# A change to a kernel

A Trainium2 kernel in Tile for eight cores. Each change is traced through the code before it is run; then its result is given, and at the end why.

## The inputs

From the reference program:

~~~python
kernel_name = 'mk_hybrid_d1_jaxref_r8_ff60ff'
~~~

The reference program's inputs, by name, type and shape, before any split over the cores:

~~~text
L0_attn_a_x: bfloat16 [8, 256, 256]
L0_attn_a_q_a_w: bfloat16 [192, 256]
L0_attn_a_q_b_w: bfloat16 [2048, 192]
L0_attn_a_kv_a_w: bfloat16 [128, 256]
L0_attn_a_kv_b_w: bfloat16 [3072, 64]
L0_attn_a_o_w: bfloat16 [256, 2048]
L0_attn_b_wq: bfloat16 [256, 16, 128]
L0_attn_b_wk: bfloat16 [256, 16, 128]
L0_attn_b_wv: bfloat16 [256, 16, 128]
L0_attn_b_wo: bfloat16 [16, 128, 256]
L0_ffn_Wg: bfloat16 [8, 256, 256]
L0_ffn_Wu: bfloat16 [8, 256, 256]
L0_ffn_Wd: bfloat16 [8, 256, 256]
L0_ffn_Wr: bfloat16 [256, 8]
L0_ffn_temperature: bfloat16 [1]
~~~

## The kernel

This version passes the check below. Lines that stand in the diff are not repeated here, as marked.

~~~python
import numpy as np
import ml_dtypes
from concourse import mybir
import concourse.bass as bass
F = mybir.dt.float32
B = mybir.dt.bfloat16
A = mybir.ActivationFunctionType
O = mybir.AluOpType
X = mybir.AxisListType.X
BF = ml_dtypes.bfloat16
CENTER = 1.0 / np.e
LOWER = 0.5 - np.log(4.0 / 3.0)
def input_shard_spec():
    return {"L0_attn_a_x": (("core_a", "core_b", "hbm"), None, None)}
def _consts():
    ident = np.eye(128, dtype=np.float32)
    perm = np.zeros((128, 384), np.float32)
    for j in range(64):
        perm[j, j] = perm[j, 64 + j] = 1.0
        perm[64 + j, 128 + j] = perm[64 + j, 192 + j] = 1.0
    for i in range(32):
        for base in (256, 320):
            perm[64 + 2 * i + 1, base + 2 * i] = -1.0
            perm[64 + 2 * i, base + 2 * i + 1] = 1.0
    t = np.arange(256, dtype=np.float32)[None, :]
    tha = (1.0 / 10000.0 ** (np.arange(0, 64, 2, dtype=np.float32) / 64)).astype(np.float32)
    anga = tha[(np.arange(128) % 64) // 2][:, None] * t
    thb = np.power(np.float32(10000.0), -np.arange(64, dtype=np.float32) / 64)
    angb = thb[np.arange(128) % 64][:, None] * t
    c0 = np.concatenate([ident, perm], 1).astype(BF)
    c1 = np.concatenate([np.cos(anga), np.sin(anga), np.cos(angb), np.sin(angb), -np.sin(angb)], 1).astype(BF)
    return c0, c1
def kernel(tc, ins, outs):
    nc = tc.nc
    V, S, G, T = nc.vector, nc.scalar, nc.gpsimd, nc.tensor
    out = outs[0]
    c0, c1 = _consts()
# ... lines 38 to 44 stand in the diff
        nc.sync.dma_start(out=x0[:], in_=ins["L0_attn_a_x"][0].rearrange("(t p) e -> p t e", p=128))
        C0 = wp.tile([128, 512], B, name="C0")
        nc.scalar.dma_start(out=C0[:], in_=c0d[:, :])
        kva = wp.tile([128, 256], B, name="kva")
        nc.sync.dma_start(out=kva[:], in_=ins["L0_attn_a_kv_a_w"][:, :])
        qa = wp.tile([96, 2, 256], B, name="qa")
        nc.sync.dma_start(out=qa[:], in_=ins["L0_attn_a_q_a_w"].rearrange("(t p) e -> p t e", p=96))
        qb = wp.tile([128, 16, 192], B, name="qb")
        kvb = ins["L0_attn_a_kv_b_w"].rearrange("(h j) c -> j h c", j=192)
        kvbk = wp.tile([64, 16, 64], B, name="kvbk")
        nc.scalar.dma_start(out=kvbk[:], in_=kvb[0:64])
        qbv = ins["L0_attn_a_q_b_w"].rearrange("(h p) r -> p h r", p=128)
        for g in range(2):
            nc.sync.dma_start(out=qb[:, g * 8:(g + 1) * 8, :], in_=qbv[:, g * 8:(g + 1) * 8, :])
        C1 = wp.tile([128, 5, 256], B, name="C1")
        nc.scalar.dma_start(out=C1[:], in_=c1d[:, :].rearrange("p (a t) -> p a t", a=5))
        kvbv = wp.tile([128, 16, 64], B, name="kvbv")
        nc.sync.dma_start(out=kvbv[:], in_=kvb[64:192])
        ow = wp.tile([128, 2, 2048], B, name="ow")
        nc.sync.dma_start(out=ow[:], in_=ins["L0_attn_a_o_w"].rearrange("(c p) f -> p c f", p=128))
        wr = wp.tile([128, 2, 8], B, name="wr")
        nc.sync.dma_start(out=wr[:], in_=ins["L0_ffn_Wr"].rearrange("(c p) e -> p c e", p=128))
        tmp_t = wp.tile([128, 1], B, name="tmp_t")
        nc.sync.dma_start(out=tmp_t[:], in_=ins["L0_ffn_temperature"][None, :].to_broadcast([128, 1]))
        wg = wp.tile([128, 2, 8, 256], B, name="wg")
        wu = wp.tile([128, 2, 8, 256], B, name="wu")
        wd = wp.tile([128, 2, 8, 256], B, name="wd")
        for e0 in (0, 4):
            for wt, nm in ((wg, "L0_ffn_Wg"), (wu, "L0_ffn_Wu"), (wd, "L0_ffn_Wd")):
                for c in range(2):
                    nc.sync.dma_start(out=wt[:, c, e0:e0 + 4, :],
                                      in_=ins[nm][e0:e0 + 4].rearrange("e (c p) f -> c p e f", p=128)[c])
        wq = wp.tile([128, 2, 16, 128], B, name="wq")
        wk_ = wp.tile([128, 2, 16, 128], B, name="wk")
        wv = wp.tile([128, 2, 2048], B, name="wv")
        wo = wp.tile([128, 16, 256], B, name="wo")
        nc.sync.dma_start(out=wq[:], in_=ins["L0_attn_b_wq"].rearrange("(c p) h d -> p c h d", p=128))
        nc.sync.dma_start(out=wk_[:], in_=ins["L0_attn_b_wk"].rearrange("(c p) h d -> p c h d", p=128))
        nc.sync.dma_start(out=wv[:], in_=ins["L0_attn_b_wv"].rearrange("(c p) h d -> p c (h d)", p=128))
        nc.sync.dma_start(out=wo[:], in_=ins["L0_attn_b_wo"].rearrange("h p m -> p h m"))
        ident = C0[:, 0:128]
# ... lines 86 to 99 stand in the diff
                eng = "sv"[ncopy[0] % 2]
                ncopy[0] += 1
            if eng == "s":
# ... lines 103 to 125 stand in the diff
            for t in range(2):
                T.transpose(pt[:, c, t * 96:(t + 1) * 96], qa[:, t, c * 128:(c + 1) * 128], ident[0:96, 0:96])
        copy(qaT[:, :, 0:192], pt[:, :, 0:192])
        copy(qaT[:, :, 192:256], pt[:, :, 128:192])
        kw = wp.tile([128, 2, 384], B, name="kw")
        for c in range(2):
            pk = ps([128, 384])
            T.matmul(pk[:], lhsT=kva[:, c * 128:(c + 1) * 128], rhs=perm, start=True, stop=True)
            copy(kw[:, c, :], pk[:])
        w2c = wp.tile([128, 16, 64], B, name="w2c")
        w2r = wp.tile([128, 16, 64], B, name="w2r")
        w2b = wp.tile([128, 16, 64], B, name="w2b")
        for g in range(2):
            pa, pb, pc, pd = ps([128, 8, 64]), ps([128, 8, 64]), ps([128, 8, 64]), ps([128, 8, 64])
            for j in range(8):
                h = g * 8 + j
                T.matmul(pa[:, j, :], lhsT=qb[0:64, h, 0:128], rhs=kvbk[:, h, :], start=True, stop=True)
                T.matmul(pb[:, j, :], lhsT=qb[64:128, h, 0:128], rhs=ident[64:128, 64:128], start=True, stop=True)
            for j in range(8):
                h = g * 8 + j
                T.matmul(pc[0:64, j, :], lhsT=qb[0:64, h, 128:192], rhs=kvbk[:, h, :], start=True, stop=True)
                T.matmul(pd[64:128, j, :], lhsT=qb[64:128, h, 128:192], rhs=ident[64:128, 64:128], start=True, stop=True)
            sl = slice(g * 8, g * 8 + 8)
            copy(w2c[:, sl, :], pa[:])
            copy(w2r[:, sl, :], pb[:])
            copy(w2b[0:64, sl, :], pc[0:64])
# ... lines 152 to 390 stand in the diff
~~~

## The check

Each version is built for the chip and then run in the instruction-level simulator with its race detector on. The run must end, and the outputs must be finite and agree with the reference within bounds. A version can fail by a data race, a semaphore race, a deadlock, NaN or inf, wrong values, a read of memory that it has not written, or a refusal by the build. The simulator fills memory that was never written with NaN and refuses most reads of bytes that still belong to an earlier tile. Tile gives a tile its slot at its first write; tiles of one tag take their slots in the order in which the code first writes them, while other ready work may be reordered; a deadlock over slots is found when the kernel is built.

## Change 1, to the kernel above

~~~diff
--- before.py
+++ after.py
@@ -38,7 +38,7 @@
     c0d = nc.inline_tensor(c0, name="const_perm")
     c1d = nc.inline_tensor(c1, name="const_rope")
     with tc.sbuf_pool(name="wts", bufs=1) as wp, tc.sbuf_pool(name="acts", bufs=1) as ap_, \
-            tc.sbuf_pool(name="work", bufs=6) as wk, tc.sbuf_pool(name="work2", bufs=2) as w2p, tc.psum_pool(name="ps", bufs=8) as pp:
+            tc.sbuf_pool(name="work", bufs=4) as wk, tc.sbuf_pool(name="work2", bufs=2) as w2p, tc.sbuf_pool(name="small", bufs=4) as sm, tc.psum_pool(name="ps", bufs=8) as pp:
         def ps(shape, dt=F):
             return pp.tile(shape, dt, tag="ps", name="ps")
         x0 = ap_.tile([128, 2, 256], B, name="x0")
@@ -86,14 +86,24 @@
         perm = C0[:, 128:512]
         cosa, sina, cosb = C1[:, 0, :], C1[:, 1, :], C1[:, 2, :]
         sinpm = C1[:, 3:5, :]
+        wr32 = wp.tile([128, 2, 8], F, name="wr32")
+        V.tensor_copy(wr32[:], wr[:])
+        id32 = wp.tile([128, 128], F, name="id32")
+        V.tensor_copy(id32[:], ident)
+        m8c = []
+        for i_ in range(2):
+            m8c.append(wp.tile([128, 8], F, name=f"m8c{i_}"))
+            V.memset(m8c[i_][:], -2.0)
+        cbias = wp.tile([128, 1], F, name="cbias")
+        V.memset(cbias[:], 0.5 - CENTER)
         mhalf = wp.tile([128, 2], F, name="mhalf")
         V.memset(mhalf[:], -0.5)
-        ebase = wp.tile([128, 2, 8], F, name="ebase")
-        V.memset(ebase[:], float(np.e))
         rtmp = wp.tile([128, 1], F, name="rtmp")
         V.reciprocal(rtmp[:], tmp_t[:])
         hrtmp = wp.tile([128, 1], F, name="hrtmp")
         V.tensor_scalar(hrtmp[:], rtmp[:], 0.5, None, op0=O.mult)
+        msched = tc.manual_schedule(engines={mybir.EngineType.PE})
+        msched.__enter__()
         ncopy = [0]
         def copy(o, i, eng=None):
             if eng is None:
@@ -103,23 +113,26 @@
                 S.copy(o, i)
             else:
                 V.tensor_copy(o, i)
-        def ln_T(x):
-            xn = w2p.tile([128, 2, 256], B, name="xn", tag="xn")
-            st = wk.tile([128, 2, 6], F, name="st", tag="st")
-            mv = wk.tile([128, 2, 2], F, name="mv", tag="mv")
-            rs = wk.tile([128, 2], F, name="rs", tag="rs")
-            xnT = w2p.tile([128, 2, 256], B, name="xnT", tag="xnT")
-            pt = ps([128, 2, 256], B)
-            for t in range(2):
-                V.bn_stats(st[:, t, :], x[:, t, :])
-                V.bn_aggr(mv[:, t, :], st[:, t, :])
-                G.tensor_scalar(rs[:, t:t + 1], mv[:, t, 1:2], 1e-5, None, op0=O.add)
-                G.tensor_tensor(rs[:, t:t + 1], rs[:, t:t + 1], mhalf[:, 0:1], op=O.pow)
-                V.tensor_scalar(xn[:, t, :], x[:, t, :], mv[:, t, 0:1], rs[:, t:t + 1], op0=O.subtract, op1=O.mult)
-                for c in range(2):
-                    T.transpose(pt[:, c, t * 128:(t + 1) * 128], xn[:, t, c * 128:(c + 1) * 128], ident)
-            V.tensor_copy(xnT[:], pt[:])
-            return xnT
+        def bc(ap, n):
+            return ap.unsqueeze(1).to_broadcast([128, n, ap.shape[-1]])
+        def ln(xt, dt, tag):
+            st = sm.tile([128, 6], F, name="st", tag="st")
+            mv = sm.tile([128, 2], F, name="mv", tag="mv")
+            rs = sm.tile([128, 1], F, name="rs", tag="rs")
+            xn = w2p.tile([128, 256], dt, name="xn", tag=tag)
+            V.bn_stats(st[:], xt)
+            V.bn_aggr(mv[:], st[:])
+            V.tensor_scalar(rs[:], mv[:, 1:2], 1e-5, None, op0=O.add)
+            G.tensor_tensor(rs[:], rs[:], mhalf[:, 0:1], op=O.pow)
+            V.tensor_scalar(xn[:], xt, mv[:, 0:1], rs[:], op0=O.subtract, op1=O.mult)
+            return xn
+        def lnT(xn, xnT, x32=None):
+            pt = ps([128, 2, 128], xn.dtype)
+            for c in range(2):
+                T.transpose(pt[:, c, :], xn[:, c * 128:(c + 1) * 128], ident if x32 is None else id32[:])
+            S.copy(xnT, pt[:])
+            if x32 is not None:
+                V.tensor_copy(x32, pt[:])
         qaT = wp.tile([128, 2, 256], B, name="qaT")
         pt = ps([128, 2, 256], B)
         for c in range(2):
@@ -152,239 +165,307 @@
             copy(w2b[64:128, sl, :], pd[64:128])
         owT = wp.tile([128, 16, 256], B, name="owT")
         wvo = wp.tile([128, 8, 256], B, name="wvo")
-        def prep_wvo():
-            for g in range(4):
-                po = ps([128, 4, 256], B)
-                for j in range(4):
-                    h = g * 4 + j
-                    for c in range(2):
-                        T.transpose(po[:, j, c * 128:(c + 1) * 128], ow[:, c, h * 128:(h + 1) * 128], ident)
-                copy(owT[:, g * 4:(g + 1) * 4, :], po[:])
-            for g in range(4):
-                pw = ps([128, 2, 256])
-                for j in range(2):
-                    h = 4 * g + 2 * j
-                    T.matmul(pw[0:64, j, :], lhsT=kvbv[:, h, :], rhs=owT[:, h, :], start=True, stop=True)
-                    T.matmul(pw[64:128, j, :], lhsT=kvbv[:, h + 1, :], rhs=owT[:, h + 1, :], start=True, stop=True)
-                copy(wvo[:, 2 * g:2 * g + 2, :], pw[:])
-        def attn_a(x, xo):
-            xnT = ln_T(x)
-            kc = ap_.tile([128, 256], B, name="kc")
-            k1 = ap_.tile([128, 256], B, name="k1")
-            k2 = ap_.tile([128, 256], B, name="k2")
-            cv = ap_.tile([128, 2, 65], B, name="cv")
-            pkk = ps([128, 2, 256])
-            pkc = ps([128, 512])
-            for m in range(2):
+        def prep_owT(g):
+            po = ps([128, 4, 256], B)
+            for j in range(4):
+                h = g * 4 + j
                 for c in range(2):
-                    T.matmul(pkk[:, m, :], lhsT=kw[:, c, (m + 1) * 128:(m + 2) * 128], rhs=xnT[:, c, :], start=c == 0, stop=c == 1)
-            for c in range(2):
-                T.matmul(pkc[:, 0:256], lhsT=kw[:, c, 0:128], rhs=xnT[:, c, :], start=c == 0, stop=c == 1)
-            for t in range(2):
-                for c in range(2):
-                    T.matmul(pkc[:, 256 + t * 64:256 + (t + 1) * 64], lhsT=xnT[:, c, t * 128:(t + 1) * 128], rhs=kw[:, c, 0:64], start=c == 0, stop=c == 1)
-            xq = ap_.tile([128, 2, 256], B, name="xq")
-            pq = ps([128, 2, 256])
-            for m in range(2):
-                for c in range(2):
-                    T.matmul(pq[:, m, :], lhsT=qaT[:, c, m * 128:(m + 1) * 128], rhs=xnT[:, c, :], start=c == 0, stop=c == 1)
-            S.copy(xq[:], pq[:])
-            S.copy(kc[:], pkc[:, 0:256])
-            S.copy(cv[:, :, 0:64], pkc[:, 256:384].rearrange("p (t c) -> p t c", t=2))
-            G.memset(cv[:, :, 64:65], 1.0)
-            kt_ = w2p.tile([128, 4, 256], B, name="kt", tag="kt")
-            V.tensor_tensor(kt_[:, 0:2, :], pkk[:], cosa.unsqueeze(1).to_broadcast([128, 2, 256]), op=O.mult)
-            V.tensor_tensor(kt_[:, 2:4, :], pkk[:], sina.unsqueeze(1).to_broadcast([128, 2, 256]), op=O.mult)
-            V.tensor_tensor(k1[:], kt_[:, 0, :], kt_[:, 3, :], op=O.add)
-            V.tensor_tensor(k2[:], kt_[:, 2, :], kt_[:, 1, :], op=O.subtract)
-            on = ap_.tile([128, 2, 16, 64], B, name="on_a", tag="on")
-            oT = ap_.tile([128, 8, 256], B, name="oT_a", tag="oT")
-            den = ap_.tile([128, 2, 16], F, name="den_a")
-            for i in range(4):
-                pc, pr = ps([128, 2, 256]), ps([128, 2, 256])
-                for j in range(2):
-                    p = 2 * i + j
-                    T.matmul(pc[:, j, :], lhsT=w2c[:, 2 * p:2 * p + 2, :], rhs=xq[:, 0, :], start=True, stop=False)
-                    T.matmul(pr[:, j, :], lhsT=w2r[:, 2 * p:2 * p + 2, :], rhs=xq[:, 0, :], start=True, stop=False)
-                    T.matmul(pc[:, j, :], lhsT=w2b[0:64, 2 * p:2 * p + 2, :], rhs=xq[0:64, 1, :], start=False, stop=True)
-                    T.matmul(pr[:, j, :], lhsT=w2b[64:128, 2 * p:2 * p + 2, :], rhs=xq[64:128, 1, :], start=False, stop=True)
-                qc = wk.tile([128, 2, 256], B, name="qc", tag="t1")
-                q1 = wk.tile([128, 2, 256], B, name="q1", tag="t2")
-                q2 = wk.tile([128, 2, 256], B, name="q2", tag="t3")
-                S.copy(qc[:], pc[:])
-                V.tensor_tensor(q1[:], pr[:], cosa.unsqueeze(1).to_broadcast([128, 2, 256]), op=O.mult)
-                V.tensor_tensor(q2[:], pr[:], sina.unsqueeze(1).to_broadcast([128, 2, 256]), op=O.mult)
-                for j in range(2):
-                    p = 2 * i + j
-                    sc = [ps([128, 2, 256]), ps([128, 2, 256])]
-                    pt = [wk.tile([128, 2, 256], B, name="pta", tag="t4") for _ in range(2)]
-                    for k in range(2):
-                        for n, (kk, qq) in enumerate(((kc, qc), (k1, q1), (k2, q2))):
-                            for h in range(2):
-                                r = slice(64 * h, 64 * h + 64)
-                                T.matmul(sc[h][:, k, :], lhsT=kk[r, k * 128:(k + 1) * 128], rhs=qq[r, j, :], start=n == 0, stop=n == 2)
-                    po = ps([128, 2, 2, 65])
+                    T.transpose(po[:, j, c * 128:(c + 1) * 128], ow[:, c, h * 128:(h + 1) * 128], ident)
+            V.tensor_copy(owT[:, g * 4:(g + 1) * 4, :], po[:])
+        def prep_wvo(g):
+            pw = ps([128, 2, 256])
+            for j in range(2):
+                h = 4 * g + 2 * j
+                T.matmul(pw[0:64, j, :], lhsT=kvbv[:, h, :], rhs=owT[:, h, :], start=True, stop=True)
+                T.matmul(pw[64:128, j, :], lhsT=kvbv[:, h + 1, :], rhs=owT[:, h + 1, :], start=True, stop=True)
+            V.tensor_copy(wvo[:, 2 * g:2 * g + 2, :], pw[:])
+        def route(x32, t):
+            z = ps([128, 8])
+            for c in range(2):
+                T.matmul(z[:], lhsT=x32[:, c, :], rhs=wr32[:, c, :], start=c == 0, stop=c == 1)
+            def tl(nm, n=8):
+                return sm.tile([128, n], F, name=nm, tag="r_" + nm)
+            th, nd, m1, w0, mx, mr, fb, se, w = [tl(n) for n in ("th", "nd", "m1", "w0", "mx", "mr", "fb", "se", "w")]
+            tt = tl("tt", 16)
+            ws, ne, S1 = [tl(n, 1) for n in ("ws", "ne", "S1")]
+            S.activation(th[:], z[:], A.Tanh, scale=hrtmp[:])
+            S.activation(nd[:], th[:], A.Abs, scale=0.5, bias=cbias[:])
+            S.activation(tt[:, 0:8], nd[:], A.Tanh, scale=5.0)
+            S.activation(tt[:, 8:16], nd[:], A.Tanh, scale=0.5 / 0.3)
+            V.tensor_scalar(m1[:], th[:], 2.0 * LOWER - 1.0, None, op0=O.is_ge)
+            V.scalar_tensor_tensor(m1[:], th[:], 0.0, m1[:], op0=O.is_le, op1=O.mult)
+            V.tensor_scalar(tt[:], tt[:], 1.0, 0.5, op0=O.add, op1=O.mult)
+            V.reciprocal(tt[:], tt[:])
+            V.scalar_tensor_tensor(w0[:], tt[:, 0:8], 1.0, m1[:], op0=O.subtract, op1=O.mult, accum_out=ws[:])
+            V.max(mx[:], tt[:, 8:16])
+            V.tensor_copy(m8c[t][:, 0:2], mx[:, 0:2])
+            V.match_replace(out=mr[:], in_to_replace=m8c[t][:], in_values=tt[:, 8:16], imm_value=1.0)
+            V.tensor_tensor(fb[:], tt[:, 8:16], mr[:], op=O.subtract)
+            V.tensor_scalar(ne[:], ws[:], 1e-8, None, op0=O.is_lt)
+            V.scalar_tensor_tensor(se[:], fb[:], ne[:], w0[:], op0=O.mult, op1=O.add, accum_out=S1[:])
+            V.tensor_scalar(S1[:], S1[:], 1e-8, None, op0=O.max)
+            V.reciprocal(S1[:], S1[:])
+            V.tensor_scalar(w[:], se[:], S1[:], None, op0=O.mult)
+            return w
+        def ffn_pre(xt, t):
+            xn = ln(xt, F, "xn32")
+            xnT = w2p.tile([128, 2, 128], B, name="xnT", tag="xnTf")
+            x32 = w2p.tile([128, 2, 128], F, name="x32", tag="x32")
+            def pe():
+                lnT(xn, xnT[:], x32[:])
+                return xnT, route(x32, t)
+            return pe
+        def ffn(pre, xs, xo, mid):
+            N, LAG = 16, 3
+            st = {}
+            hs = {}
+            acc = [None, None]
+            for n in range(N + LAG):
+                mid(n)
+                if n < N:
+                    t, e = divmod(n, 8)
+                    if e == 0:
+                        st[t] = pre[t]()
+                    xnT, w = st[t]
+                    pg = ps([128, 2, 2, 128])
+                    for i, wt in enumerate((wg, wu)):
+                        for f in range(2):
+                            for c in range(2):
+                                T.matmul(pg[:, i, f, :], lhsT=wt[:, c, e, f * 128:(f + 1) * 128], rhs=xnT[:, c, :], start=c == 0, stop=c == 1)
+                    sg = wk.tile([128, 2, 128], B, name="sg", tag="t1")
+                    hT = wk.tile([128, 2, 128], B, name="hT", tag="t2")
+                    S.activation(sg[:], pg[:, 0], A.Silu)
+                    V.tensor_tensor(hT[:], pg[:, 1], sg[:], op=O.mult)
+                    hs[n] = hT
+                if n >= LAG:
+                    m = n - LAG
+                    t, e = divmod(m, 8)
+                    hT, w = hs.pop(m), st[t][1]
+                    po = ps([128, 256])
+                    for f in range(2):
+                        T.matmul(po[:], lhsT=hT[:, f, :], rhs=wd[:, f, e, :], start=f == 0, stop=f == 1)
+                    src = xs[t] if e == 0 else acc[t][:]
+                    acc[t] = xo[t] if e == 7 else w2p.tile([128, 256], F, name="acc", tag=f"acc{t}")
+                    if e % 2 == 1:
+                        V.scalar_tensor_tensor(acc[t][:], po[:], w[:, e:e + 1], src, op0=O.mult, op1=O.add)
+                    else:
+                        es = w2p.tile([128, 256], F, name="es", tag="es")
+                        S.activation(es[:], po[:], A.Copy, scale=w[:, e:e + 1])
+                        G.tensor_tensor(acc[t][:], es[:], src, op=O.add)
+        x0f = x0
+        xnTa = ap_.tile([128, 2, 256], B, name="xnTa")
+        for t in range(2):
+            xn = ln(x0[:, t, :], B, "xnb")
+            lnT(xn, xnTa[:, :, t * 128:(t + 1) * 128])
+        kc = ap_.tile([128, 256], B, name="kc")
+        k1 = ap_.tile([128, 256], B, name="k1")
+        k2 = ap_.tile([128, 256], B, name="k2")
+        cv = ap_.tile([128, 2, 65], B, name="cv")
+        G.memset(cv[:, :, 64:65], 1.0)
+        pq = ps([128, 2, 256])
+        for m in range(2):
+            for c in range(2):
+                T.matmul(pq[:, m, :], lhsT=qaT[:, c, m * 128:(m + 1) * 128], rhs=xnTa[:, c, :], start=c == 0, stop=c == 1)
+        pkk = ps([128, 2, 256])
+        pkc = ps([128, 512])
+        for m in range(2):
+            for c in range(2):
+                T.matmul(pkk[:, m, :], lhsT=kw[:, c, (m + 1) * 128:(m + 2) * 128], rhs=xnTa[:, c, :], start=c == 0, stop=c == 1)
+        for c in range(2):
+            T.matmul(pkc[:, 0:256], lhsT=kw[:, c, 0:128], rhs=xnTa[:, c, :], start=c == 0, stop=c == 1)
+        for t in range(2):
+            for c in range(2):
+                T.matmul(pkc[:, 256 + t * 64:256 + (t + 1) * 64], lhsT=xnTa[:, c, t * 128:(t + 1) * 128], rhs=kw[:, c, 0:64], start=c == 0, stop=c == 1)
+        xq = ap_.tile([128, 2, 256], B, name="xq")
+        S.copy(xq[:], pq[:])
+        kt_ = ap_.tile([128, 4, 256], B, name="kt", tag="kt")
+        V.tensor_tensor(kt_[:, 0:2, :], pkk[:], bc(cosa, 2), op=O.mult)
+        V.tensor_tensor(kt_[:, 2:4, :], pkk[:], bc(sina, 2), op=O.mult)
+        S.copy(kc[:], pkc[:, 0:256])
+        S.copy(cv[:, :, 0:64], pkc[:, 256:384].rearrange("p (t c) -> p t c", t=2))
+        V.tensor_tensor(k1[:], kt_[:, 0, :], kt_[:, 3, :], op=O.add)
+        V.tensor_tensor(k2[:], kt_[:, 2, :], kt_[:, 1, :], op=O.subtract)
+        pta = [ap_.tile([128, 2, 256], B, name=f"pta{h}", tag=f"pt{h}") for h in range(16)]
+        on = [ap_.tile([128, 16, 64], B, name=f"ona{t}", tag=f"on{t}") for t in range(2)]
+        oTa = [ap_.tile([128, 8, 128], B, name=f"oTa{t}", tag=f"oT{t}") for t in range(2)]
+        denA = ap_.tile([128, 2, 16], F, name="denA")
+        qs = {}
+        def a_q(p):
+            pc, pr = ps([128, 256]), ps([128, 256])
+            T.matmul(pc[:], lhsT=w2c[:, 2 * p:2 * p + 2, :], rhs=xq[:, 0, :], start=True, stop=False)
+            T.matmul(pr[:], lhsT=w2r[:, 2 * p:2 * p + 2, :], rhs=xq[:, 0, :], start=True, stop=False)
+            T.matmul(pc[:], lhsT=w2b[0:64, 2 * p:2 * p + 2, :], rhs=xq[0:64, 1, :], start=False, stop=True)
+            T.matmul(pr[:], lhsT=w2b[64:128, 2 * p:2 * p + 2, :], rhs=xq[64:128, 1, :], start=False, stop=True)
+            qc = wk.tile([128, 256], B, name="qc", tag="t1")
+            q1 = wk.tile([128, 256], B, name="q1", tag="t2")
+            q2 = wk.tile([128, 256], B, name="q2", tag="t3")
+            S.copy(qc[:], pc[:])
+            V.tensor_tensor(q1[:], pr[:], cosa, op=O.mult)
+            V.tensor_tensor(q2[:], pr[:], sina, op=O.mult)
+            qs[p] = (qc, q1, q2)
+        def a_s(p):
+            sc = [ps([128, 2, 256]), ps([128, 2, 256])]
+            for k in range(2):
+                for n, (kk, qq) in enumerate(zip((kc, k1, k2), qs[p])):
                     for h in range(2):
-                        S.activation(pt[h][:], sc[h][:], A.Exp)
-                        for t in range(2):
-                            for k in range(2):
-                                T.matmul(po[:, t, h, :], lhsT=pt[h][:, k, t * 128:(t + 1) * 128], rhs=cv[:, k, :], start=k == 0, stop=k == 1)
-                    rc = wk.tile([128, 2, 2], F, name="rc", tag="rc")
-                    V.tensor_copy(den[:, :, 2 * p:2 * p + 2], po[:, :, :, 64])
-                    V.reciprocal(rc[:], po[:, :, :, 64])
-                    for t in range(2):
-                        V.tensor_tensor(on[:, t, 2 * p:2 * p + 2, :], po[:, t, :, 0:64], rc[:, t, :].unsqueeze(2).to_broadcast([128, 2, 64]), op=O.mult)
-            for g in range(2):
-                pt = ps([128, 4, 256], B)
-                for j in range(4):
-                    p = 4 * g + j
-                    for t in range(2):
-                        T.transpose(pt[:, j, t * 128:(t + 1) * 128], on[:, t, 2 * p:2 * p + 2, :], ident)
-                copy(oT[:, 4 * g:4 * g + 4, :], pt[:], "s")
-            for t in range(2):
-                po = ps([128, 256])
-                for p in range(8):
-                    T.matmul(po[:], lhsT=oT[:, p, t * 128:(t + 1) * 128], rhs=wvo[:, p, :], start=p == 0, stop=p == 7)
-                V.tensor_tensor(xo[:, t, :], po[:], x[:, t, :], op=O.add)
-        def route(xnT):
-            z = ps([128, 2, 8])
-            for t in range(2):
-                for c in range(2):
-                    T.matmul(z[:, t, :], lhsT=xnT[:, c, t * 128:(t + 1) * 128], rhs=wr[:, c, :], start=c == 0, stop=c == 1)
-            def tl(nm, shape=(128, 2, 8)):
-                return wk.tile(list(shape), F, name=nm, tag="r_" + nm)
-            inh, nd, e1, w, fb, m8, mr, t1 = [tl(n) for n in ("inh", "nd", "e1", "w", "fb", "m8", "mr", "t1")]
-            ws, ne, rr = [tl(n, (128, 2, 1)) for n in ("ws", "ne", "rr")]
-            S.activation(inh[:], z[:], A.Tanh, scale=hrtmp[:])
-            V.tensor_scalar(inh[:], inh[:], 0.5, 0.5, op0=O.mult, op1=O.add)
-            V.tensor_scalar(nd[:], inh[:], CENTER, None, op0=O.subtract)
-            V.scalar_tensor_tensor(nd[:], nd[:], -1.0, nd[:], op0=O.mult, op1=O.max)
-            G.tensor_scalar(e1[:], nd[:], -10.0, None, op0=O.mult)
-            G.tensor_tensor(e1[:], ebase[:], e1[:], op=O.pow)
-            G.tensor_scalar(fb[:], nd[:], -1.0 / 0.3, None, op0=O.mult)
-            G.tensor_tensor(fb[:], ebase[:], fb[:], op=O.pow)
-            V.tensor_scalar(w[:], inh[:], LOWER, None, op0=O.is_ge)
-            V.scalar_tensor_tensor(w[:], inh[:], 0.5, w[:], op0=O.is_le, op1=O.mult)
-            V.tensor_tensor(w[:], w[:], e1[:], op=O.mult)
-            V.reduce_sum(ws[:], w[:], axis=X)
-            V.tensor_scalar(ne[:], ws[:], 1e-8, None, op0=O.is_lt)
-            for t in range(2):
-                V.max(m8[:, t, :], fb[:, t, :])
-            V.memset(m8[:, :, 2:8], -2.0)
-            for t in range(2):
-                V.match_replace(out=mr[:, t, :], in_to_replace=m8[:, t, :], in_values=fb[:, t, :], imm_value=0.0)
-            V.tensor_tensor(fb[:], fb[:], mr[:], op=O.subtract)
-            V.reduce_sum(rr[:], fb[:], axis=X)
-            V.tensor_scalar(rr[:], rr[:], 1e-8, None, op0=O.max)
-            V.reciprocal(rr[:], rr[:])
-            V.tensor_tensor(rr[:], rr[:], ne[:], op=O.mult)
-            V.tensor_tensor(fb[:], fb[:], rr[:].to_broadcast([128, 2, 8]), op=O.mult)
-            V.tensor_tensor(w[:], w[:], fb[:], op=O.add)
-            V.reduce_sum(ws[:], w[:], axis=X)
-            V.tensor_scalar(ws[:], ws[:], 1e-8, None, op0=O.max)
-            V.reciprocal(ws[:], ws[:])
-            V.tensor_tensor(w[:], w[:], ws[:].to_broadcast([128, 2, 8]), op=O.mult)
-            return w
-        def ffn(x, xo):
-            xnT = ln_T(x)
-            w = route(xnT)
-            acc = x
-            for e in range(8):
-                pg, pu = ps([128, 2, 256]), ps([128, 2, 256])
-                for wt, p_ in ((wg, pg), (wu, pu)):
-                    for f in range(2):
-                        for c in range(2):
-                            T.matmul(p_[:, f, :], lhsT=wt[:, c, e, f * 128:(f + 1) * 128], rhs=xnT[:, c, :], start=c == 0, stop=c == 1)
-                sg = wk.tile([128, 2, 256], B, name="sg", tag="t1")
-                hT = wk.tile([128, 2, 256], B, name="hT", tag="t2")
-                S.activation(sg[:], pg[:], A.Silu)
-                V.tensor_tensor(hT[:], pu[:], sg[:], op=O.mult)
-                po = ps([128, 2, 256])
-                na = xo if e == 7 else w2p.tile([128, 2, 256], F, name="acc", tag="acc")
-                for t in range(2):
-                    for f in range(2):
-                        T.matmul(po[:, t, :], lhsT=hT[:, f, t * 128:(t + 1) * 128], rhs=wd[:, f, e, :], start=f == 0, stop=f == 1)
-                for t in range(2):
-                    V.scalar_tensor_tensor(na[:, t, :], po[:, t, :], w[:, t, e:e + 1], acc[:, t, :], op0=O.mult, op1=O.add)
-                acc = na
-        def attn_b(x, xo):
-            xnT = ln_T(x)
-            vs = ap_.tile([128, 2, 16, 129], B, name="vs")
-            G.memset(vs[:, :, :, 128:129], 1.0)
-            on = ap_.tile([128, 2, 16, 128], B, name="on_b", tag="on")
-            oT = ap_.tile([128, 16, 256], B, name="oT_b", tag="oT")
-            den = ap_.tile([128, 2, 16], F, name="den_b")
-            def rope(wt, p):
-                pe = ps([128, 2, 256])
+                        r = slice(64 * h, 64 * h + 64)
+                        T.matmul(sc[h][:, k, :], lhsT=kk[r, k * 128:(k + 1) * 128], rhs=qq[r, :], start=n == 0, stop=n == 2)
+            for h in range(2):
+                S.activation(pta[2 * p + h][:], sc[h][:], A.Exp)
+        def a_av(t, h0, nh):
+            po = ps([128, nh, 65])
+            for j in range(nh):
+                for k in range(2):
+                    T.matmul(po[:, j, :], lhsT=pta[h0 + j][:, k, t * 128:(t + 1) * 128], rhs=cv[:, k, :], start=k == 0, stop=k == 1)
+            rc = sm.tile([128, 4], F, name="rc", tag="rc")
+            V.tensor_copy(denA[:, t, h0:h0 + nh], po[:, :, 64])
+            V.reciprocal(rc[:, 0:nh], po[:, :, 64])
+            V.tensor_tensor(on[t][:, h0:h0 + nh, :], po[:, :, 0:64], rc[:, 0:nh].unsqueeze(2).to_broadcast([128, nh, 64]), op=O.mult)
+        def a_T(t):
+            pt = ps([128, 8, 128], B)
+            for p in range(8):
+                T.transpose(pt[:, p, :], on[t][:, 2 * p:2 * p + 2, :], ident)
+            S.copy(oTa[t][:], pt[:])
+        def a_o(t, xin, xo):
+            po = ps([128, 256])
+            for p in range(8):
+                T.matmul(po[:], lhsT=oTa[t][:, p, :], rhs=wvo[:, p, :], start=p == 0, stop=p == 7)
+            V.tensor_tensor(xo[:], po[:], xin, op=O.add)
+        def xt(nm, dt=F):
+            return [ap_.tile([128, 256], dt, name=f"{nm}_{t}") for t in range(2)]
+        x1, x2, x3, mine = xt("x1"), xt("x2"), xt("x3"), xt("mine", B)
+        a_q(0)
+        for p in range(8):
+            if p < 7:
+                a_q(p + 1)
+            a_s(p)
+            if 1 <= p <= 4:
+                prep_owT(p - 1)
+            if 4 <= p <= 7:
+                prep_wvo(p - 4)
+            if p % 2 == 1 and p >= 3:
+                a_av(0, 2 * (p - 3), 4)
+        a_av(0, 12, 4)
+        a_av(1, 0, 4)
+        a_T(0)
+        a_o(0, x0[:, 0, :], x1[0])
+        pre = [ffn_pre(x1[0][:], 0)]
+        for g in range(1, 4):
+            a_av(1, 4 * g, 4)
+        a_T(1)
+        a_o(1, x0[:, 1, :], x1[1])
+        pre.append(ffn_pre(x1[1][:], 1))
+        xnb = {}
+        def mid1(n):
+            if n == 13:
+                xnb[0] = ln(x2[0][:], B, "xnb")
+        ffn(pre, [x1[0][:], x1[1][:]], x2, mid1)
+        vs = [ap_.tile([128, 16, 129], B, name=f"vs{t}") for t in range(2)]
+        for t in range(2):
+            G.memset(vs[t][:, :, 128:129], 1.0)
+        onb = [ap_.tile([128, 16, 128], B, name=f"onb{t}", tag=f"on{t}") for t in range(2)]
+        oTb = [ap_.tile([128, 16, 128], B, name=f"oTb{t}", tag=f"oT{t}") for t in range(2)]
+        denB = ap_.tile([128, 2, 16], F, name="denB")
+        qk = [ap_.tile([128, 2, 2, 256], B, name=f"qk{p}") for p in range(8)]
+        ptb = [ap_.tile([128, 384], B, name=f"ptb{h}", tag=f"pt{h}") for h in range(16)]
+        xnTb = [ap_.tile([128, 2, 128], B, name=f"xnTb{t}") for t in range(2)]
+        def b_qk(p, t, pool_add):
+            ts = slice(t * 128, (t + 1) * 128)
+            pe = ps([128, 2, 2, 128])
+            for i, wt in enumerate((wq, wk_)):
                 for eo in range(2):
                     for c in range(2):
                         for h in range(2):
-                            T.matmul(pe[64 * h:64 * h + 64, eo, :], lhsT=wt[:, c, 2 * p + h, eo * 64:(eo + 1) * 64], rhs=xnT[:, c, :], start=c == 0, stop=c == 1)
-                qe = wk.tile([128, 2, 256], B, name="qe", tag="t1")
-                ca = wk.tile([128, 2, 256], B, name="ca", tag="t2")
-                sb_ = wk.tile([128, 2, 256], B, name="sb_", tag="t3")
-                qo = wk.tile([128, 2, 256], B, name="qo", tag="t4")
-                S.copy(qe[:], pe[:])
-                V.tensor_tensor(ca[:], qe[:], cosb.unsqueeze(1).to_broadcast([128, 2, 256]), op=O.mult)
-                V.tensor_tensor(sb_[:], qe[:], sinpm, op=O.mult)
-                V.tensor_tensor(qo[:, 0, :], ca[:, 0, :], sb_[:, 1, :], op=O.add)
-                V.tensor_tensor(qo[:, 1, :], ca[:, 1, :], sb_[:, 0, :], op=O.add)
-                return qo
-            for p in range(8):
-                q = rope(wq, p)
-                k = rope(wk_, p)
-                t, g = p // 4, p % 4
-                pv = ps([128, 512])
-                for c in range(2):
-                    T.matmul(pv[:], lhsT=xnT[:, c, t * 128:(t + 1) * 128], rhs=wv[:, c, g * 512:(g + 1) * 512], start=c == 0, stop=c == 1)
-                S.copy(vs[:, t, 4 * g:4 * g + 4, 0:128], pv[:].rearrange("p (h d) -> p h d", h=4))
-                sc = [ps([128, 384]), ps([128, 384])]
-                for kt, (oc, qs) in enumerate(((slice(0, 256), slice(0, 256)), (slice(256, 384), slice(128, 256)))):
-                    for eo in range(2):
-                        for h in range(2):
-                            r = slice(64 * h, 64 * h + 64)
-                            T.matmul(sc[h][:, oc], lhsT=k[r, eo, kt * 128:(kt + 1) * 128], rhs=q[r, eo, qs], start=eo == 0, stop=eo == 1)
-                for h in range(2):
-                    hh = 2 * p + h
-                    pt = ap_.tile([128, 384], B, name=f"ptb{hh}")
-                    S.activation(pt[:], sc[h][:], A.Exp, scale=1.0 / 128.0)
-                    dg = pt[:].rearrange("p (a b) -> p a b", b=128)[:, 0:3:2, :]
-                    G.affine_select(dg, dg, pattern=[[0, 2], [1, 128]], compare_op=O.is_ge, fill=0.0, base=0, channel_multiplier=-1)
-                    pts.append(pt)
-            for hh in range(16):
-                pt = pts[hh]
-                po = ps([128, 2, 129])
-                T.matmul(po[:, 0, :], lhsT=pt[:, 0:128], rhs=vs[:, 0, hh, :], start=True, stop=True)
-                T.matmul(po[:, 1, :], lhsT=pt[:, 128:256], rhs=vs[:, 0, hh, :], start=True, stop=False)
-                T.matmul(po[:, 1, :], lhsT=pt[:, 256:384], rhs=vs[:, 1, hh, :], start=False, stop=True)
-                V.tensor_copy(den[:, :, hh], po[:, :, 128])
-                rc = wk.tile([128, 2], F, name="rcb", tag="rcb")
-                V.reciprocal(rc[:], po[:, :, 128])
-                V.tensor_tensor(on[:, :, hh, :], po[:, :, 0:128], rc[:].unsqueeze(2).to_broadcast([128, 2, 128]), op=O.mult)
-                if hh % 4 == 3:
-                    pT = ps([128, 4, 256], B)
-                    for j in range(4):
-                        for t in range(2):
-                            T.transpose(pT[:, j, t * 128:(t + 1) * 128], on[:, t, hh - 3 + j, :], ident)
-                    copy(oT[:, hh - 3:hh + 1, :], pT[:], "s")
+                            T.matmul(pe[64 * h:64 * h + 64, i, eo, :], lhsT=wt[:, c, 2 * p + h, eo * 64:(eo + 1) * 64], rhs=xnTb[t][:, c, :], start=c == 0, stop=c == 1)
+            qe = wk.tile([128, 4, 128], B, name="qe", tag="t1")
+            ca = wk.tile([128, 2, 2, 128], B, name="ca", tag="t2")
+            sb_ = wk.tile([128, 2, 2, 128], B, name="sb_", tag="t3")
+            S.copy(qe[:], pe[:].rearrange("p a b t -> p (a b) t"))
+            V.tensor_tensor(ca[:].rearrange("p a b t -> p (a b) t"), qe[:], bc(cosb[:, ts], 4), op=O.mult)
+            V.tensor_tensor(sb_[:], qe[:].rearrange("p (a b) t -> p a b t", a=2), sinpm[:, :, ts].unsqueeze(1).to_broadcast([128, 2, 2, 128]), op=O.mult)
+            en = G if pool_add else V
+            for eo in range(2):
+                en.tensor_tensor(qk[p][:, :, eo, ts], ca[:, :, eo, :], sb_[:, :, 1 - eo, :], op=O.add)
+        def b_v(t, g, eng):
+            pv = ps([128, 512])
+            for c in range(2):
+                T.matmul(pv[:], lhsT=xnTb[t][:, c, :], rhs=wv[:, c, g * 512:(g + 1) * 512], start=c == 0, stop=c == 1)
+            copy(vs[t][:, 4 * g:4 * g + 4, 0:128], pv[:].rearrange("p (h d) -> p h d", h=4), eng)
+        def b_s(p):
+            sc = [ps([128, 384]), ps([128, 384])]
+            for kt, (oc, qs_) in enumerate(((slice(0, 256), slice(0, 256)), (slice(256, 384), slice(128, 256)))):
+                for eo in range(2):
+                    for h in range(2):
+                        r = slice(64 * h, 64 * h + 64)
+                        T.matmul(sc[h][:, oc], lhsT=qk[p][r, 1, eo, kt * 128:(kt + 1) * 128], rhs=qk[p][r, 0, eo, qs_], start=eo == 0, stop=eo == 1)
+            for h in range(2):
+                pt = ptb[2 * p + h]
+                S.activation(pt[:], sc[h][:], A.Exp, scale=1.0 / 128.0)
+                dg = pt[:].rearrange("p (a b) -> p a b", b=128)[:, 0:3:2, :]
+                G.affine_select(dg, dg, pattern=[[0, 2], [1, 128]], compare_op=O.is_ge, fill=0.0, base=0, channel_multiplier=-1)
+        def b_av(t, h0, nh):
+            po = ps([128, nh, 129])
+            for j in range(nh):
+                pt = ptb[h0 + j]
+                if t == 0:
+                    T.matmul(po[:, j, :], lhsT=pt[:, 0:128], rhs=vs[0][:, h0 + j, :], start=True, stop=True)
+                else:
+                    T.matmul(po[:, j, :], lhsT=pt[:, 128:256], rhs=vs[0][:, h0 + j, :], start=True, stop=False)
+                    T.matmul(po[:, j, :], lhsT=pt[:, 256:384], rhs=vs[1][:, h0 + j, :], start=False, stop=True)
+            rc = sm.tile([128, 4], F, name="rc", tag="rc")
+            V.tensor_copy(denB[:, t, h0:h0 + nh], po[:, :, 128])
+            V.reciprocal(rc[:, 0:nh], po[:, :, 128])
+            V.tensor_tensor(onb[t][:, h0:h0 + nh, :], po[:, :, 0:128], rc[:, 0:nh].unsqueeze(2).to_broadcast([128, nh, 128]), op=O.mult)
+        def b_T(t, g):
+            pT = ps([128, 8, 128], B)
+            for j in range(8):
+                T.transpose(pT[:, j, :], onb[t][:, 8 * g + j, :], ident)
+            S.copy(oTb[t][:, 8 * g:8 * g + 8, :], pT[:])
+        def b_o(t):
+            po = ps([128, 256])
+            for h in range(16):
+                T.matmul(po[:], lhsT=oTb[t][:, h, :], rhs=wo[:, h, :], start=h == 0, stop=h == 15)
+            V.tensor_tensor(x3[t][:], po[:], x2[t][:], op=O.add)
+        lnT(xnb[0], xnTb[0][:])
+        xnb[1] = ln(x2[1][:], B, "xnb")
+        for p in range(8):
+            b_qk(p, 0, p % 2 == 1)
+            if p % 2 == 1:
+                b_v(0, p // 2, "s")
+        lnT(xnb[1], xnTb[1][:])
+        avd = 0
+        for p in range(8 + 3):
+            if p < 8:
+                b_qk(p, 1, p % 2 == 1)
+            if 2 <= p < 10:
+                b_s(p - 2)
+            if p < 8 and p % 2 == 1:
+                b_v(1, p // 2, "v")
+            while avd + 3 <= 2 * (p - 3) and avd < 15:
+                b_av(0, avd, 3)
+                avd += 3
+        b_av(0, 15, 1)
+        b_av(1, 0, 3)
+        b_T(0, 0)
+        b_T(0, 1)
+        b_av(1, 3, 3)
+        b_av(1, 6, 3)
+        b_o(0)
+        pre = [ffn_pre(x3[0][:], 0)]
+        b_av(1, 9, 3)
+        b_av(1, 12, 3)
+        b_av(1, 15, 1)
+        b_T(1, 0)
+        b_T(1, 1)
+        b_o(1)
+        pre.append(ffn_pre(x3[1][:], 1))
+        ffn(pre, [x3[0][:], x3[1][:]], mine, lambda n: None)
+        msched.__exit__(None, None, None)
+        every = ap_.tile([128, 2, 8, 256], B, name="every")
+        with tc.collective(replica_groups=[list(range(8))], shared_outs=[every[:]], sems=2) as cc:
             for t in range(2):
-                po = ps([128, 256])
-                for h in range(16):
-                    T.matmul(po[:], lhsT=oT[:, h, t * 128:(t + 1) * 128], rhs=wo[:, h, :], start=h == 0, stop=h == 15)
-                V.tensor_tensor(xo[:, t, :], po[:], x[:, t, :], op=O.add)
-        pts = []
-        prep_wvo()
-        x1 = ap_.tile([128, 2, 256], F, name="x1")
-        x2 = ap_.tile([128, 2, 256], F, name="x2")
-        x3 = ap_.tile([128, 2, 256], F, name="x3")
-        mine = ap_.tile([128, 2, 256], B, name="mine")
-        attn_a(x0, x1)
-        ffn(x1, x2)
-        attn_b(x2, x3)
-        ffn(x3, mine)
-        every = ap_.tile([128, 8, 512], B, name="every")
-        with tc.collective(replica_groups=[list(range(8))], shared_outs=[every[:]], sems=1) as cc:
-            (recv,) = cc.sems
-            cc.remote_dma_broadcast_einops(every[:], mine[:].rearrange("p t e -> p (t e)"), remote_sem=recv, repeat="R p f -> S p R f")
-            cc.wait_inc(recv, 16, acquire=[every[:]])
-        nc.sync.dma_start(out=out.rearrange("r (t p) e -> p r t e", p=128), in_=every[:].rearrange("p r (t e) -> p r t e", t=2))
+                cc.remote_dma_broadcast_einops(every[:, t], mine[t][:], remote_sem=cc.sems[t], repeat="R p f -> S p R f")
+            for t in range(2):
+                cc.wait_inc(cc.sems[t], 16, acquire=[every[:, t]])
+        for t in range(2):
+            nc.sync.dma_start(out=out.rearrange("r (t p) e -> t p r e", p=128)[t], in_=every[:, t])
~~~

### Trace

1. The diff, in order.
   - Pools: `work` goes from 6 to 4 buffers, and a `small` pool with 4 is added.
   - Constants: `wr32`, `id32`, `m8c`, `cbias` are added and `ebase` goes. `manual_schedule` is entered for PE.
   - `ln`/`lnT` replace `ln_T`; `prep_owT`/`prep_wvo` are split by group.
   - `route` and `ffn` now work per 128-token half, with `LAG` 3.
   - Attention A becomes `a_q`, `a_s`, `a_av`, `a_T`, `a_o`, with `pta` tags `pt0..15` and tags `on{t}`, `oT{t}`.
   - Attention B becomes `b_qk`, `b_v`, `b_s`, `b_av`, `b_T`, `b_o`, on the same tags.
   - The collective uses two semaphores over halves of `every`.

2. SBUF space, per partition.
   - `wts`: C0 1024, kva 512, qa 1024, qb 6144, kvbk 2048, C1 2560, kvbv 2048, ow 8192, three expert weights 24576, wq and wk 16384, wv 8192, wo 8192, qaT 1024, kw 1536, three w2 tiles 6144, owT 8192, wvo 4096. With about 694 of small tiles this is 102582.
   - `acts`: x0 through kt 6916, pt tags 16384, on 8192, oT 8192, x tiles and mine 7168, dens 256, vs 8256, qk 16384, xnTb 1024, every 8192, so 80964.
   - `work`: 3×4×1024 = 12288. `work2`: 12288. `small`: 416×4 = 1664.
   - The total is 209786. The Trainium skill's page on SBUF gives about 208 KiB usable, 212992. It fits by about 3 KB on the printed lines.

3. PSUM shapes. `[128,2,2,128]` and `[128,512]` in F are 2048 bytes. `[128,8,128]` in B is 2048. `[128,3,129]` in F is 1548, and `[128,4,65]` is 1040. Each fits one bank. In `b_qk` the two h groups run interleaved, but on partitions 0-63 and 64-127, so different quadrants. The skill's PSUM page calls groups in different quadrants independent. In `a_s` the two h groups use separate tiles.

4. Does four-deep `t2` starve `ffn`? At n=3, hT[3] takes the fourth slot while hT[0..2] are held; then m=0 is consumed. At n=4, hT[4] needs hT[0]'s slot, whose reader was already issued at n=3. At n=18 only m=15 remains. No cycle over `t2`. For `acc{t}`, two slots cover source and destination: e=2 takes e=0's slot, and its reader e=1 is done earlier.

5. Does pinned PE order read too early in attention A? `prep_owT(p-1)` runs at p=1..4 and `prep_wvo(p-4)` at p=4..7. At p=4 owT group 3 is written and wvo group 0 reads heads 0-3 from p=1. Coverage of `a_av(0, 2*(p-3), 4)`: p=3 gives heads 0-3, p=5 gives 4-7, p=7 gives 8-11, and the call after the loop gives 12-15. For t=1 the calls start at 0, 4, 8, 12. All of `on[0]` and `on[1]` is written before `a_T`.

6. `mid1` reads `x2[0]` at n=13; it is written at m=7, so n=10. `lnT(xnb[0])` follows. `xnTb[0]` exists before the t=0 `b_qk` loop, and `xnTb[1]` before the t=1 one. `b_s(p-2)` at p=2..9 covers pairs 0..7 and reads qk halves written two trips earlier. `b_v(1, …)` runs at p=1,3,5,7, before the first `b_av(1, …)`. These close.

7. Does attention B cover all 16 heads for t=0? The writer is `while avd + 3 <= 2 * (p - 3) and avd < 15`, with p from `range(8 + 3)`, so p ends at 10.
   - p=0..3: bound at most 0, no call. p=4: bound 2, none.
   - p=5: bound 4, heads 0-2, avd=3.
   - p=6: bound 6, heads 3-5, avd=6.
   - p=7: bound 8, and 9 exceeds it.
   - p=8: bound 10, heads 6-8, avd=9.
   - p=9: bound 12, heads 9-11, avd=12.
   - p=10: bound 14, and 15 exceeds it, so none.

   The loop ends with avd=12. The next line is `b_av(0, 15, 1)`, a literal 15, writing head 15 only. Heads 12, 13, 14 of `onb[0]` get no call.

8. Does another line write them? `onb[t]` is written only by the `V.tensor_tensor(onb[t][:, h0:h0 + nh, :], …)` inside `b_av`. The other calls all have t=1: 0, 3, 6, 9, 12, 15, which do cover 0-15. No memset touches `onb`. So `onb[0][:, 12:15, :]`, bytes 3072 to 3839 of each partition's slot, is left unwritten.

9. Who reads it? `b_T(0, 1)` runs `T.transpose(pT[:, j, :], onb[t][:, 8 * g + j, :], ident)` for j=0..7, heads 8-15; j=4,5,6 read heads 12-14. The slot's tag `on0` earlier held `ona0`, `[128, 16, 64]` in bf16, only bytes 0-2047. So 3072-3839 were written by neither tile: this is memory never written, not merely stale data. If run through, the NaN fill passes the PE into `pT`, `oTb[0]`, `b_o(0)` and `x3[0]`, and thus the output. The first event is the read itself.

10. Remaining places. `G.tensor_tensor` in `ffn` uses `es` and `src`, both SBUF, so GpSimd touches no PSUM; `affine_select` works on `ptb` in SBUF. In `lnT` the S and V reads of `pt` touch one bank, and Tile orders same-bank accesses by two engines. The two collective semaphores each have one broadcast and one wait of 16, with their own half of `every`.

11. Weighing: the space margin is thin but closes on the sum, and the slot checks show no cycle. The t=0 head gap comes from constant Python arithmetic, so it occurs on every schedule. The forecast is a read of never-written memory at `b_T(0, 1)`; NaN in the output is the same fault named one step later.

Verdict before the run: it reads memory that it has not written, or goes out of bounds (chance of passing: 4 in 100).

### Result

The version produced NaN or inf.

~~~text
concourse.bass_interp.WorkerFailure: Worker process crashed during simulation: 1 (exit code 1), 2 (exit code 1), 3 (exit code 1), 4 (exit code 1), 5 (exit code 1), 6 (exit code 1), 7 (exit code 1), 8 (exit code 1)
Worker 1 raised bass_rust.NonfiniteError: ps_1861 has 49152 nan elements, 37.5%
(The other workers' errors are in this exception's `raised`, and on stderr.)
~~~

## Trying a fix

Steps 7 to 9 found this. `ps_1861` is the `pT` of `b_T(0, 1)`: 49152 of its 128×8×128 elements are 3 heads of 8, the 37.5% reported, so heads 12 to 14. The repair must supply that one three-head call before `b_av(0, 15, 1)`, after the last `b_s`.

~~~diff
--- before.py
+++ after.py
@@ -445,4 +445,5 @@
                 b_av(0, avd, 3)
                 avd += 3
+        b_av(0, 12, 3)
         b_av(0, 15, 1)
         b_av(1, 0, 3)
~~~

The calls for t=0 now start at 0, 3, 6, 9, 12 and 15 and cover 16 heads, as those for t=1 do. `ptb` 12 to 14 and `vs[0]` are written by then. The new call takes one bank of `ps` and one `rc`, both rotating, and no new SBUF. The second `ffn` and the collective over halves have not yet shown a result; their indices and counts agree on reading, so they are the smaller risk. Chance of passing: 88 in 100.

The patched version passed the check.

The pass confirms that the missing call was the fault and that `onb[0]` has a writer for each head once it is added; the patched version was not run on a chip. The patch cures the fault and gives up no part of the change. One correction: "must supply that one three-head call before `b_av(0, 15, 1)`" is too narrow, since any place after the last `b_s` and before `b_T(0, 1)` would do.

## Why change 1 failed

The deciding rule comes from the check's description: memory that was never written holds NaN. By the code, `ona0` filled only bytes 0 to 2047 of the `on0` slot, so it left the bytes of heads 12 to 14 unwritten. Before the change, `for hh in range(16)` wrote every head, with no remainder to hand over.

On a chip the run would be harmed as well, by the code: `b_o(0)` sums all 16 heads, so three heads of leftover bytes would enter `x3[0]` and the output (not run).

The trace in hindsight. The forecast was right about the cause, in steps 7 to 9. Its named event was off: step 9's "The first event is the read itself", repeated by step 11's "The forecast is a read of never-written memory", does not match the message, since the simulator let the fill through and reported NaN in a `ps` tile. Step 9's own NaN path through the PE into `pT` is what was reported. The numbers recounted hold: avd=12, bytes 3072 to 3839, and 209786 bytes per partition, a sum that leaves out the padding of small tiles. The patched version passing settles the doubts about space, slots and the collective in the simulator.

To carry over. When a loop with a lagging bound hands its remainder to calls with literal indices, run the loop to its last trip and check that its final counter leaves no gap before the first literal, so that every head the later transpose reads has a writer.
